# A change to a kernel

A Trainium2 kernel in raw Bass. Each change is traced through the code before it is run; then its result is given, and at the end why.

## The inputs

From the reference program:

~~~python
kernel_name = 'mk_lm_tower_d2_tok_ids4096_r4_f92cc0'
~~~

The reference program's inputs, by name, type and shape:

~~~text
x: int32 [8, 512]
L0_tok_embed_table: float32 [8000, 1024]
L0_tok_W1: float32 [4, 128, 256]
L0_tok_b1: float32 [4, 256]
L0_tok_W2: float32 [4, 256, 256]
L0_tok_b2: float32 [4, 256]
L0_tok_W3: float32 [4, 256, 1024]
L0_tok_b3: float32 [4, 1024]
L0_attn_bv_q: float32 [4, 256]
L0_attn_bv_k: float32 [4, 256]
L0_attn_bv_v: float32 [4, 256]
L0_ffn_base_W: float32 [1024, 1024]
L0_ffn_base_b: float32 [1024]
L0_ffn_router_W: float32 [15, 1024]
L0_ffn_router_b: float32 [15]
L0_ffn_A: float32 [8, 16, 1024]
L0_ffn_B: float32 [8, 1024, 16]
L0_ffn_expert_map: int32 [15]
L1_attn_w_down: float32 [128, 1024]
L1_attn_b_down: float32 [128]
L1_attn_w_up: float32 [1024, 128]
L1_attn_b_up: float32 [1024]
L1_attn_gate1: float32 []
L1_attn_hy_in_w: float32 [552, 128]
L1_attn_hy_conv_w: float32 [288, 1, 7]
L1_attn_hy_conv_b: float32 [288]
L1_attn_hy_dt_bias: float32 [4]
L1_attn_hy_A_log: float32 [4]
L1_attn_hy_D: float32 [4]
L1_attn_hy_fcD_w: float32 [4, 256]
L1_attn_hy_norm_w: float32 [256]
L1_attn_hy_out_w: float32 [128, 256]
L1_ffn_A: float32 [64, 16, 1024]
L1_ffn_B: float32 [64, 1024, 16]
L1_ffn_Wr: float32 [64, 1024]
~~~

## The kernel

This version passes the check below. Parts that the changes do not touch are left out, as marked.

~~~python
from contextlib import ExitStack
import numpy as np
import concourse.bass as bass
from concourse import mybir
F32 = mybir.dt.float32
F32R = mybir.dt.float32r
I32 = mybir.dt.int32
ACT = mybir.ActivationFunctionType
ALU = mybir.AluOpType
AX = mybir.AxisListType.X
ds = bass.ds
P = 128
B, T, D = 8, 512, 1024
TT = T // P
DC = D // P
N_TOK, CANVAS, E_POS, HID = 8000, 125, 4, 256
N_POS = CANVAS * E_POS
H, HD = 4, 256
HC = HD // P
NR, E0, R0 = 15, 8, 16
RA = NR + 1 + E0 * R0
DM, DIN, DST, NH, HDIM, DCONV = 128, 256, 16, 4, 64, 7
# ... lines 23 to 28 left out
NB = BF + NH
# ... lines 30 to 49 left out
        self.eng, self.sem, self.n = eng, sem, 0
# ... lines 51 to 57 left out
class Norm:
    def __init__(self, nc, ctx, name):
        sb = lambda n, s: ctx.enter_context(nc.sbuf_tensor(name + n, s, F32))
        self.stats, self.mean_var, self.var, self.rstd = sb("stats", [P, 2, 6]), sb("mv", [P, 2]), sb("var", [P, 1]), sb("rstd", [P, 1])
        self.scale, self.shift = sb("scale", [P, 1]), sb("shift", [P, 1])
        self.var_ready = ctx.enter_context(nc.semaphore(name + "var_ready"))
        self.rstd_ready = ctx.enter_context(nc.semaphore(name + "rstd_ready"))
    def rows(self, dve, chain, dst, src, n):
        dve.bn_stats(self.stats[:, 0, :], src[:, 0:D // 2])
        chain(dve.bn_stats(self.stats[:, 1, :], src[:, D // 2:D]))
        chain(dve.bn_aggr(self.mean_var[:], self.stats[:]))
        dve.tensor_scalar(self.var[:], self.mean_var[:, 1:2], EPS, None, ALU.add).then_inc(self.var_ready, 1)
        dve.wait_ge(self.rstd_ready, n + 1)
        return dve.tensor_scalar(dst, src, self.mean_var[:, 0:1], self.rstd[:, 0:1], ALU.subtract, ALU.mult)
    def with_residual(self, dve, chain, rows):
        dve.tensor_scalar(self.scale[:], self.rstd[:], 1.0, None, ALU.add)
        chain(dve.scalar_tensor_tensor(self.shift[:], self.mean_var[:, 0:1], -1.0, self.rstd[:], ALU.mult, ALU.mult))
        return dve.tensor_scalar(rows, rows, self.scale[:, 0:1], self.shift[:, 0:1], ALU.mult, ALU.add)
    def serve(self, pool, neg_half, n):
        pool.wait_ge(self.var_ready, n + 1)
        pool.tensor_tensor(self.rstd[:], self.var[:], neg_half[:], ALU.pow).then_inc(self.rstd_ready, 1)
def tables(nc, I, persist, W, scratch):
    ident, ids_emb, ids_pos = persist["ident"], persist["ids_emb"], persist["ids_pos"]
    baseH, baseL, qk, vb = W["baseH"], W["baseL"], W["qk"], W["vb"]
# ... lines 82 to 130 stand in the diff
            act.dma_start(W["lora_b"][:], I["lora_b"]).then_inc(const_ld, 16)
            act.dma_start(W["down"][:], I["w_down"].rearrange("(c p) n -> p c n", p=P)).then_inc(const_ld, 16)
            act.dma_start(W["b_down"][:], I["b_down"]).then_inc(const_ld, 16)
            act.dma_start(W["base_b"][:], I["base_b"].to_broadcast([P, D])).then_inc(const_ld, 16)
            act.dma_start(W["router_b"][:], I["router_b"].to_broadcast([P, NR])).then_inc(const_ld, 16)
            act.dma_start(W["emap_i"][:], I["expert_map"].to_broadcast([P, NR])).then_inc(const_ld, 16)
            for c in range(2):
# ... lines 138 to 155 stand in the diff
            pool.affine_select(out=ident[:], in_=ident[:], compare_op=ALU.not_equal, fill=1.0, base=0,
# ... lines 157 to 166 stand in the diff
            chain(dve.tensor_scalar(turns[:], turns[:], pos_in[:, 1:2], ROUND, ALU.add, ALU.add))
            chain(dve.tensor_scalar(turns[:], turns[:], -ROUND, None, ALU.add))
            chain(dve.scalar_tensor_tensor(ang[:], turns[:], -PI_A, ang[:], ALU.mult, ALU.add))
            chain(dve.scalar_tensor_tensor(ang[:], turns[:], -PI_B, ang[:], ALU.mult, ALU.add))
# ... lines 171 to 176 stand in the diff
            chain(dve.tensor_scalar(t2[:], idf[:], float(N_TOK + N_POS), None, ALU.is_ge))
            chain(dve.tensor_tensor(idf[:], idf[:], t0[:], ALU.add))
            chain(dve.tensor_scalar(t0[:], t1[:], -1.0, 1.0, ALU.mult, ALU.add))
            chain(dve.tensor_tensor(t0[:], t0[:], idf[:], ALU.mult))
# ... lines 181 to 205 stand in the diff
                dve.tensor_tensor(baseL[:, c, :], stage[:, c % 2, :], baseH[:, c, :].bitcast(F32),
# ... lines 207 to 229 stand in the diff
            for e in range(E0):
                last = dve.tensor_scalar(W["onehot"][:, e, :], W["emap"][:], float(e), None, ALU.is_equal)
            chain(last)
# ... lines 233 to 268 stand in the diff
        sb = lambda n, s, d=F32: ctx.enter_context(nc.sbuf_tensor(n, s, d))
# ... lines 270 to 276 stand in the diff
        room = nc.lookup_mloc(kT).addr
        x2HL = [nc.alloc_sbuf_tensor_at(f"x2_{k}", [P, DC, P], F32R, offset=room + k * D * 4) for k in range(4)]
        att = sb("att", [P, 2, TT, T])
        att_flat = att[:].rearrange("p a s t -> p (a s t)")
        x3 = [att_flat[:, k * D:(k + 1) * D] for k in range(2)]
        x3T = [att_flat[:, (2 + k) * D:(3 + k) * D].rearrange("p (c t) -> p c t", c=DC) for k in range(2)]
        xT_flat = xT[:].rearrange("p c t -> p (c t)")
        x2 = [xT_flat[:, k * D:(k + 1) * D] for k in range(2)]
        x2F = [xT_flat[:, (2 + k) * D:(3 + k) * D].rearrange("p (c t) -> p c t", c=DC) for k in range(2)]
        x2H, x2L = [x2HL[0][:], x2HL[2][:]], [x2HL[1][:], x2HL[3][:]]
        hres = sb("hres", [P, TT, D])
        hw, hwT = sb("hw", [P, E0 * R0]), sb("hwT", [P, P])
        lg, rep, ex, top = sb("lg", [P, NR]), sb("rep", [P, NR]), sb("ex", [P, NR]), sb("top", [P, 8])
        pr, w8 = sb("pr", [P, E0, NR]), sb("w8", [P, E0])
        nmax, esum, rinv = sb("nmax", [P, 1]), sb("esum", [P, 1]), sb("rinv", [P, 1])
        cur_emb, cur_pos = sb("cur_emb", [P, TT], I32), sb("cur_pos", [P, TT], I32)
        ps = lambda n, s: ctx.enter_context(nc.psum_tensor(n, s, F32))
        ptr = ps("ptr", [P, 2, 512])
# ... lines 295 to 301 stand in the diff
        ra_full, ra_free, nmax_ready, ex_ready = sem("ra_full"), sem("ra_free"), sem("nmax_ready"), sem("ex_ready")
        hw_ready, x3_ready, down_full, down_out = sem("hw_ready"), sem("x3_ready"), sem("down_full"), sem("down_out")
        res_ready, res_stored, vchain, h2_done = sem("res_ready"), sem("res_stored"), sem("vchain2"), sem("h2_done")
        out_half, x2F_ready = sem("out_half"), sem("x2F_ready")
        TRN = DC + 5 * TT
        block = ctx.enter_context(nc.Block())
        raw_ra, baseH, baseL, lora_b, down = W["raw_ra"], W["baseH"], W["baseL"], W["lora_b"], W["down"]
        @block.gpsimd
        def _(pool):
            neg_half = persist["neg_half"]
            def gather_tokens():
                for t in range(TT):
                    pool.indirect_dma_start(emb[:, t, :], None, I["embed"],
                                            bass.IndirectOffsetOnAxis(ap=cur_emb[:, t:t + 1], axis=0),
                                            bounds_check=N_TOK - 1, oob_is_err=False).then_inc(emb_part, 16)
            def gather_positions(i):
                pool.wait_ge(emb_part, i * 64 + 64)
                pool.sem_inc(gather_go, 1)
                for t in range(TT):
                    pool.indirect_dma_start(emb[:, t, :], None, scratch["pos"],
# ... lines 322 to 328 stand in the diff
            with pool.Fori(0, B) as b:
                norm.serve(pool, neg_half, b * NORMS + TT)
                pool.wait_ge(emb_used, b + 1)
                pool.sem_inc(gather_go, 1)
                pool.wait_ge(idx_ready, b + 2)
                pool.sem_inc(gather_go, 1)
                gather_tokens()
                norm.serve(pool, neg_half, b * NORMS + TT + 1)
                gather_positions(b + 1)
                for n in range(TT + 2, NORMS + TT):
                    norm.serve(pool, neg_half, b * NORMS + n)
        @block.sync
        def _(sp):
            with sp.Fori(0, B) as b:
                for t in range(TT):
                    sp.wait_ge(res_ready, b * TT + t + 1)
                    sp.dma_start(scratch["res"][ds(b, 1), t, :, :].rearrange("a p d -> (a p) d"),
# ... lines 346 to 348 left out
        def _(dve):
            chain = Chain(dve, vchain)
            def next_lists(i):
                dve.tensor_copy(cur_emb[:], persist["ids_emb"][:, ds(i * TT, TT)])
                dve.tensor_copy(cur_pos[:], persist["ids_pos"][:, ds(i * TT, TT)]).then_inc(idx_ready, 1)
            def norm1(i, t):
                if t == 0:
                    dve.wait_ge(emb_ready, i * 64 + 64)
                norm.rows(dve, chain, x1[:, t, :], emb[:, t, :], count()).then_inc(x1_ready, 1)
# ... lines 358 to 361 left out
            def scale_k(n0):
                for c in range(DC):
                    dve.wait_ge(tr_out, n0 + c + 3)
                    dve.tensor_scalar(kT[:, c, :], xT[:, c, :], W["qk"][:, c:c + 1], None, ALU.mult).then_inc(k_ready, 1)
# ... lines 366 to 370 left out
            with dve.Fori(0, B) as b:
                done[:] = [b * NORMS + TT, 0]
                next_lists(b + 1)
                def mask(h):
                    for s in range(TT):
                        dve.wait_ge(sc_sig, b * H * TT + h * TT + s + 3)
                        diag = att[:, h % 2, s, s * P:(s + 1) * P]
                        dve.tensor_tensor(diag, diag, causal[:], ALU.mult).then_inc(att_ready, 1)
                def add_head(h):
                    cols = slice(h * HD, (h + 1) * HD)
                    dve.wait_ge(out_full, b * (H + TT) + h + 1)
# ... lines 382 to 387 left out
                    dve.wait_ge(out_free, b * (H + TT) + h + 3)
                    chain(dve.tensor_tensor(acc, acc, emb[:, :, cols], ALU.add))
                def add_last_head(half):
# ... lines 391 to 393 left out
                    else:
                        dve.wait_ge(out_full, b * (H + TT) + h + 1)
                    ts, cols = slice(2 * half, 2 * half + 2), slice(h * HD, (h + 1) * HD)
# ... lines 397 to 399 left out
                    if half == 1:
                        dve.engine_nop().then_inc(out_free, 1)
                    chain(dve.tensor_tensor(acc, acc, emb[:, ts, cols], ALU.add))
                    if half == 1:
                        dve.engine_nop().then_inc(emb_used, 1)
# ... lines 405 to 412 left out
                def norm2(t):
                    norm.rows(dve, chain, x2[t % 2], hres[:, t, :], count()).then_inc(x2_ready, 1)
                    dve.tensor_tensor(hres[:, t, :], hres[:, t, :], W["base_b"][:], ALU.add).then_inc(h2_done, 1)
                def low_part(t):
                    dve.wait_ge(tr_out, b * TRN + DC + TR2[t] + 4)
                    dve.tensor_tensor(x2L[t % 2], x2F[t % 2], x2H[t % 2].bitcast(F32), ALU.subtract).then_inc(x2L_ready, 1)
                def route(t):
# ... lines 420 to 434 left out
                    dve.engine_nop().then_inc(hw_ready, 1)
                    dve.engine_nop().then_inc(ra_free, 1)
                def add_ffn(t):
                    dve.wait_ge(out_full, b * (H + TT) + H + t + 1)
                    dve.wait_ge(h2_done, b * TT + t + 1)
                    dve.tensor_tensor(hres[:, t, :], hres[:, t, :], pout[:, t % 2, :], ALU.add).then_inc(out_free, 1)
                    dve.wait_ge(out_free, b * (H + TT) + H + t + 3)
# ... lines 442 to 457 left out
        def _(act):
# ... lines 459 to 464 left out
            def take_x1(n0):
                for c in range(DC):
                    act.wait_ge(tr_full, n0 + c + 1)
                    act.activation(xT[:, c, :], ptr[:, (TR1 + c) % 2, :], ACT.Copy).then_inc(tr_out, 1)
            take_x1(0)
            with act.Fori(0, B) as b:
                for h in range(H):
                    if h >= 2:
                        act.wait_ge(out_full, b * (H + TT) + h - 1)
                    for s in range(TT):
                        k = h * TT + s
                        act.wait_ge(sc_full, b * H * TT + k + 1)
                        act.activation(att[:, h % 2, s, s * P:T], psc[:, k % 2, 0:T - s * P], ACT.Sigmoid,
                                       scale=4.0 * HD ** -0.5).then_inc(sc_sig, 1)
                def take2(t):
                    n0 = DC + TR2[t]
                    src = [ptr[:, (n0 + g) % 2, :].rearrange("p (c t) -> p c t", c=DC // 2) for g in range(2)]
                    half = [slice(g * DC // 2, (g + 1) * DC // 2) for g in range(2)]
                    for g in range(2):
                        act.wait_ge(tr_full, b * TRN + n0 + g + 1)
                        act.activation(x2F[t % 2][:, half[g], :], src[g], ACT.Copy).then_inc(x2F_ready, 1)
                    for g in range(2):
                        act.activation(x2H[t % 2][:, half[g], :], src[g], ACT.Copy).then_inc(tr_out, 1)
                def take3(t):
                    for g in range(2):
                        n = DC + TR3[t] + g
                        act.wait_ge(tr_full, b * TRN + n + 1)
                        src = ptr[:, n % 2, :].rearrange("p (c t) -> p c t", c=DC // 2)
                        act.activation(x3T[t % 2][:, g * DC // 2:(g + 1) * DC // 2, :], src, ACT.Copy).then_inc(tr_out, 1)
                take2(0)
                for t in range(TT):
                    act.wait_ge(nmax_ready, b * TT + t + 1)
                    act.activation(ex[:], lg[:], ACT.Exp, bias=nmax[:, 0:1], accum_out=esum[:, 0:1]).then_inc(ex_ready, 1)
# ... lines 498 to 501 left out
                    act.activation(hwT[:], ptr[:, n % 2, 0:P], ACT.Copy).then_inc(tr_out, 1)
# ... lines 503 to 507 left out
                act.activation(persist["xm"][:, ds(b, T, B)], psc[:, 1, :], ACT.Gelu,
                               bias=W["b_down"][:, 0:1]).then_inc(down_out, 1)
        @block.tensor
        def _(pe):
# ... lines 512 to 519 left out
            with pe.Fori(0, B) as b:
# ... lines 521 to 523 left out
                def scores(h):
                    pe.wait_ge(k_ready, b * DC + HC * (h + 1))
                    for s in range(TT):
                        k = h * TT + s
                        pe.wait_ge(sc_sig, b * H * TT + k + 1)
# ... lines 529 to 534 left out
                def attn_out(h):
                    pe.wait_ge(att_ready, b * H * TT + (h + 1) * TT)
                    pe.wait_ge(out_free, b * (H + TT) + h + 1)
# ... lines 538 to 552 left out
                def turn(src, n0):
                    for g in range(2):
                        dst = bank(n0 + g)
# ... lines 556 to 568 left out
                def base(t):
                    pe.wait_ge(out_free, b * (H + TT) + H + t + 1)
# ... lines 571 to 580 left out
                def turn_hw(t):
                    pe.wait_ge(hw_ready, b * TT + t + 1)
                    dst = bank(DC + TRW[t])
                    pe.transpose(dst[:, 0:P], hw[:], ident[:]).then_inc(tr_full, 1)
# ... lines 585 to 616 left out
def hydra(nc, I, persist, scratch):
    ident = persist["ident"]
    with ExitStack() as ctx:
        sb = lambda n, s, d=F32: ctx.enter_context(nc.sbuf_tensor(n, s, d))
        sem = lambda n: ctx.enter_context(nc.semaphore(n))
# ... lines 622 to 628 left out
        bias = sb("bias", [P, NB])
# ... lines 630 to 636 left out
        before = sb("before", [P, DCONV - 1 + B, BF])
# ... lines 638 to 650 left out
        py, po = ps("py", [P, 2, 512]), ps("po", [P, 2, 512])
        cur_ready = sem("cur_ready")
        w_ld, w_ready, w_half = sem("hw_ld"), sem("hw_ready2"), sem("w_half")
# ... lines 654 to 666 left out
        def spread_tiles(eng, k, tiles):
            mask = block_mask[:].rearrange("p (a n) -> p a n", a=1).broadcast_to([P, NH, P])
            for n in tiles:
                src = mixT[k][:, n, :].rearrange("p (a t h) -> p h a t", a=1, h=NH).broadcast_to([P, NH, 16, B])
# ... lines 671 to 682 left out
        def _(sp):
            for dst, name in ((in_w[:], "in_z"), (conv_in[:], "in_x"), (bcdt_w[:], "in_bcdt"), (conv_bx[:], "conv_bx"),
                              (conv_x[:], "conv_x"), (norm_w[:], "hy_norm")):
                sp.dma_start(dst, I[name]).then_inc(w_ld, 16)
            sp.dma_start(bias[:], I["hy_bias"].to_broadcast([P, NB])).then_inc(w_ld, 16)
            sp.dma_start(conv_bc[:].rearrange("p c k -> p (c k)"), I["conv_bc"].to_broadcast([P, DCONV * DTB])).then_inc(w_ld, 16)
            sp.dma_start(fcd[:], I["fcd"].rearrange("(c p) n -> p c n", p=P)).then_inc(w_ld, 16)
            sp.dma_start(out_w[:], I["hy_out"].rearrange("(c p) n -> p c n", p=P)).then_inc(w_ld, 16)
            sp.dma_start(a_half[:], I["a_log"].to_broadcast([P, 2 * NH])).then_inc(w_ld, 16)
            sp.dma_start(gate[:, 0:1], I["gate1"].to_broadcast([P, 1])).then_inc(w_ld, 16)
            def bounce(i, k):
                sp.wait_ge(mix_ready, i + 1)
                sp.dma_start(scratch["mix"][ds(i * P, P), :], mix[k][:].rearrange("p s c -> p (s c)")).then_inc(mix_st[k], 16)
# ... lines 696 to 742 left out
        def _(act):
            act.wait_ge(w_ld, 16 * NW)
            act.wait_ge(w_ready, 1)
            act.activation(a_half[:], a_half[:], ACT.Exp, scale=0.5).then_inc(w_ready, 1)
# ... lines 747 to 751 left out
            def take_x(i, k, blk):
                if blk == 0:
                    awaited(act, xc_ready, i)
                for c in range(2):
                    act.wait_ge(cv_full, i * 8 + 2 * blk + c + 1)
                    cols = slice(blk * 512, (blk + 1) * 512)
                    act.activation(xraw[:, c, cols], pcv[:, c, :], ACT.Copy)
                    act.activation(xs[k][:, c, cols], pcv[:, c, :], ACT.Copy, scale=conv_x[:, c, DCONV - 1:DCONV]).then_inc(cv_out, 1)
# ... lines 760 to 762 left out
            def silu_x(i, k):
                act.wait_ge(xc_ready, i + 1)
                for c in range(2):
                    act.activation(xs[k][:, c, :], xs[k][:, c, :], ACT.Silu, bias=conv_bx[:, c:c + 1]).then_inc(xs_ready, 1)
# ... lines 767 to 770 left out
            def take_rows(i):
                act.wait_ge(t_full, i + 1)
                act.activation(before[:, DCONV - 1:, :], pst[:, 0, 0:B * BF].rearrange("p (s n) -> p s n", s=B), ACT.Copy).then_inc(t_out, 1)
# ... lines 774 to 776 left out
            def take_gates(i, k):
                act.wait_ge(g_full, i + 1)
                act.activation(rows[k][:, :, BF:NB], pst[:, 1, 0:B * NH].rearrange("p (s n) -> p s n", s=B), ACT.Copy).then_inc(g_out, 1)
            def take_xrows(i, k, half):
                for n in (2 * half, 2 * half + 1):
                    act.wait_ge(xr_full, i * 4 + n + 1)
                    act.activation(xrow[k][:, 2 * n:2 * n + 2, :],
                                   pst[:, n % 2, :].rearrange("p (a c) -> p a c", a=2), ACT.Copy).then_inc(xr_out, 1)
# ... lines 785 to 787 left out
            def root(i, blk):
                act.wait_ge(o_full, i * 2 + blk + 1)
                act.activation(rs[:], po[:, 1, :], ACT.Ln, bias=eps_col[:, 0:1], scale=1.0 / DIN).then_inc(log_ready, 1)
                act.wait_ge(log_ready, i * 2 + blk + 1)
                act.activation(rs[:], rs[:], ACT.Exp, scale=-0.5).then_inc(rs_ready, 1)
            def soft(i):
                act.wait_ge(u_ready, i + 1)
                act.activation(u[:], u[:], ACT.Exp).then_inc(ln_ready, 1)
                act.wait_ge(ln_ready, i * 2 + 1)
                act.activation(ln1[:], u[:], ACT.Ln, bias=1.0).then_inc(ln_ready, 1)
            def decays(i):
                act.wait_ge(dec_in, i + 1)
                act.activation(dec[:], dec[:], ACT.Exp, scale=-1.0).then_inc(dec_ready, 1)
# ... lines 801 to 840 left out
        def _(dve):
            chain = Chain(dve, vchain)
            dve.wait_ge(w_ld, 16 * NW)
# ... lines 844 to 875 left out
            def softplus(i, k):
                raw = raw_dt(k)
                dve.wait_ge(ln_ready, i * 2 + 2)
                chain(dve.tensor_scalar(pol[:], u[:], -1.0 / 6, None, ALU.mult))
                for coef in (1.0 / 5, -1.0 / 4, 1.0 / 3, -1.0 / 2, 1.0):
                    chain(dve.scalar_tensor_tensor(pol[:], pol[:], coef, u[:], ALU.add, ALU.mult))
                chain(dve.tensor_tensor(pol[:], pol[:], ln1[:], ALU.subtract))
                chain(dve.scalar_tensor_tensor(pol[:], u[:], 0.0625, pol[:], ALU.is_lt, ALU.mult))
                chain(dve.tensor_tensor(pol[:], pol[:], ln1[:], ALU.add))
                chain(dve.scalar_tensor_tensor(dt[:], raw, 0.0, pol[:], ALU.max, ALU.add))
                ah = a_half[:].rearrange("p (a h) -> p a h", a=1).broadcast_to([P, B, 2 * NH])
                chain(dve.tensor_tensor(dec[:], dt[:], ah, ALU.mult))
                chain(dve.scalar_tensor_tensor(dec[:], dec[:], 1e18, ah, ALU.min, ALU.mult))
                dve.tensor_scalar(dec[:], dec[:], 200.0, None, ALU.min).then_inc(dec_in, 1)
# ... lines 890 to 897 left out
            def mixing(i, k):
# ... lines 899 to 913 left out
                dve.tensor_tensor(flat[:, 0:B * B:B + 1, :], r[:, :, BF:NB], bias[:, BF:NB].rearrange("p (a h) -> p a h", a=1)
                                  .broadcast_to([P, B, NH]), ALU.add).then_inc(mix_ready, 1)
# ... lines 916 to 918 left out
            def convolve(i, k):
                dve.wait_ge(xraw_ready, i + 1)
                for d in range(1, DCONV):
                    for c in range(2):
                        acc = xs[k][:, c, :].rearrange("p (q s) -> p q s", s=B)[:, :, d:B]
                        src = xraw[:, c, :].rearrange("p (q s) -> p q s", s=B)[:, :, 0:B - d]
# ... lines 925 to 927 left out
                dve.engine_nop().then_inc(xc_ready, 1)
            def gated(i, k, blk):
                dve.wait_ge(y_full, i * 2 + blk + 1)
                cols = slice(blk * 512, (blk + 1) * 512)
                dve.tensor_tensor(yz[:], py[:], zs[k][:, :, cols], ALU.mult).then_inc(yz_ready, 1)
# ... lines 933 to 971 left out
        def _(pe):
            pe.wait_ge(w_ld, 16 * NW)
# ... lines 974 to 992 left out
            def project_gates(i, k):
                pe.wait_ge(xs_ready, i * 2 + 2)
                for s in range(B):
                    dst = pst[:, 1, s * NH:(s + 1) * NH]
# ... lines 997 to 1071 left out
def experts(nc, I, persist, scratch, out):
    ident, neg_half, xm = persist["ident"], persist["neg_half"], persist["xm"]
    KR = KE * RANK
    with ExitStack() as ctx:
        sb = lambda n, s, d=F32: ctx.enter_context(nc.sbuf_tensor(n, s, d))
        sem = lambda n: ctx.enter_context(nc.semaphore(n))
# ... lines 1078 to 1091 left out
        w_ld, stage_ld, stage_used, stage_high = sem("ew_ld"), [sem(f"estage{k}") for k in range(4)], sem("estage_used"), sem("estage_high")
# ... lines 1093 to 1116 left out
        def _(sp):
            for n, (src, _, _, c) in enumerate(chunks):
                if n >= TT:
                    sp.wait_ge(stage_used, n - TT + 1)
                sp.dma_start(h[:, n % TT, :], src[c * P:(c + 1) * P, :]).then_inc(stage_ld[n % TT], 16)
            def load(t):
                if t.exists:
                    awaited(sp, out_st[t.k], 16 * t.i)
                    sp.dma_start(h[:, t.k, :], scratch["res"][at(t.i), t.k, :, :].rearrange("a p d -> (a p) d")).then_inc(res_ld[t.k], 16)
# ... lines 1126 to 1140 left out
        def _(pool):
            def bias(t):
# ... lines 1143 to 1149 left out
            pool.wait_ge(w_ld, 48)
# ... lines 1151 to 1153 left out
        def _(act):
            act.dma_start(wr[:], I["wr"].rearrange("(c p) n -> p c n", p=P)).then_inc(w_ld, 16)
            act.dma_start(up[:], I["w_up"]).then_inc(w_ld, 16)
            act.dma_start(b_up[:], I["b_up"].to_broadcast([P, D])).then_inc(w_ld, 16)
            for n, (_, high, _, c) in enumerate(chunks):
                act.wait_ge(stage_ld[n % TT], 16 * (n // TT + 1))
                act.activation(high[:, c, :], h[:, n % TT, :], ACT.Copy).then_inc(stage_high, 1)
            def take_mid(t):
                if t.exists:
                    awaited(act, up_full, 2 * t.n - 2)
                    act.activation(mid[:, t.k % 2, :], xm[:, ds(t.i + t.k * P * B, P, B)], ACT.Copy).then_inc(mid_ready, 1)
            def step(t):
                if t.after(-1).exists:
                    last = t.after(-1)
                    for g in range(2):
                        act.wait_ge(t6_full, 2 * last.n + g + 1)
                        act.activation(gH[:, 4 * g:4 * g + 4, :], ptr[:, g, :].rearrange("p (c t) -> p c t", c=4), ACT.Copy).then_inc(t6_high, 1)
                if t.exists:
                    act.wait_ge(nmax_ready, t.n + 1)
                    act.activation(ex[:], sc[:], ACT.Exp, bias=nmax[:, 0:1]).then_inc(ex_ready, 1)
                take_mid(t.after(2))
                if t.after(1).exists:
                    nxt = t.after(1)
                    src = [ptr[:, g, :].rearrange("p (c t) -> p c t", c=4) for g in range(2)]
                    for g in range(2):
                        act.wait_ge(t5_full, 2 * nxt.n + g + 1)
                        act.activation(xF[:, 4 * g:4 * g + 4, :], src[g], ACT.Copy).then_inc(xF_ready, 1)
                    for g in range(2):
                        act.activation(xH[:, 4 * g:4 * g + 4, :], src[g], ACT.Copy).then_inc(t5_out, 1)
# ... lines 1183 to 1185 left out
        def _(dve):
            chain = Chain(dve, vchain)
            for n, (_, high, low, c) in enumerate(chunks):
                dve.wait_ge(stage_high, n + 1)
                dve.tensor_tensor(low[:, c, :], h[:, n % TT, :], high[:, c, :].bitcast(F32), ALU.subtract).then_inc(stage_used, 1)
# ... lines 1191 to 1197 left out
            def gates(t):
                dve.wait_ge(sc_full, t.n + 1)
                chain(dve.tensor_copy(sc[:], psc[:, 0:KE]))
                dve.engine_nop().then_inc(sc_used, 1)
# ... lines 1202 to 1219 left out
            def step(t):
# ... lines 1221 to 1225 left out
                if last.exists:
                    for g in range(2):
                        dve.wait_ge(t6_high, 2 * last.n + g + 1)
                        dve.tensor_tensor(gL[:, 4 * g:4 * g + 4, :], ptr[:, g, :].rearrange("p (c t) -> p c t", c=4),
                                          gH[:, 4 * g:4 * g + 4, :].bitcast(F32), ALU.subtract).then_inc(t6_low, 1)
# ... lines 1231 to 1234 left out
                if nxt.exists:
                    dve.wait_ge(t5_out, 2 * nxt.n + 2)
                    dve.tensor_tensor(xL[:], xF[:], xH[:].bitcast(F32), ALU.subtract).then_inc(xL_ready, 1)
# ... lines 1238 to 1245 left out
        def _(pe):
            pe.wait_ge(w_ld, 48)
# ... lines 1248 to 1298 left out
def at(i):
    return slice(i, i + 1) if isinstance(i, int) else ds(i, 1)
def program(nc, I, out, stages=4, dbg=None):
    with ExitStack() as ctx:
        sb = lambda n, s, d=F32: ctx.enter_context(nc.sbuf_tensor(n, s, d))
        persist = {"ident": sb("ident", [P, P]), "causal": sb("causal", [P, P]), "xm": sb("xm", [P, T * B]), "neg_half": sb("neg_half", [P, 1]),
                   "ids_emb": sb("ids_emb", [P, (B + 1) * TT], I32), "ids_pos": sb("ids_pos", [P, (B + 1) * TT], I32)}
        scratch = {"pos": nc.dram_tensor("pos_rows", [N_POS, D], F32).ap(),
                   "res": nc.dram_tensor("residual", [B, TT, P, D], F32).ap(),
                   "mix": nc.dram_tensor("mixing", [2 * T, B * B * NH], F32).ap()}
        with ExitStack() as wctx:
            wb = lambda n, s, d=F32: wctx.enter_context(nc.sbuf_tensor(n, s, d))
            W = {"baseH": wb("baseH", [P, DC, D], F32R), "baseL": wb("baseL", [P, DC, D], F32R),
# ... lines 1312 to 1318 stand in the diff
            hydra(nc, I, persist, scratch)
        if dbg:
            dbg(nc, persist, scratch)
        if stages >= 4:
            experts(nc, I, persist, scratch, out)
def layout(inputs):
    a = {k: np.asarray(v) for k, v in inputs.items()}
    f = np.float32
    half = P // 2
    freq = np.exp(np.arange(half, dtype=f) * f(-np.log(100.0) / (half - 1))).astype(f)
    pos_const = np.zeros((P, 2 + N_POS), f)
    pos_const[:, 0] = np.concatenate([freq, freq])
    pos_const[half:, 1] = 0.25
    pos_const[:, 2:] = np.arange(N_POS, dtype=f)
    ids = np.zeros((P, (B + 1) * TT), np.int32)
    ids[:, :B * TT] = a["x"].reshape(B * TT, P).T
    row = lambda v: np.ascontiguousarray(v.reshape(1, -1))
    con = np.ascontiguousarray
    ra_w = np.zeros((D, RA), f)
    ra_w[:, :NR] = a["L0_ffn_router_W"].T
    ra_w[:, NR + 1:] = a["L0_ffn_A"].reshape(E0 * R0, D).T
    b12 = np.stack([a["L0_tok_b1"], a["L0_tok_b2"]], 1).reshape(E_POS * 2, 2, P)
    return {
# ... lines 1342 to 1348 stand in the diff
        "in_z": con(a["L1_attn_hy_in_w"][:DIN].T), "in_x": con(a["L1_attn_hy_in_w"][DIN:2 * DIN].T),
        "in_bcdt": con(a["L1_attn_hy_in_w"][2 * DIN:].T),
        "conv_bx": con(a["L1_attn_hy_conv_b"][:DIN].reshape(2, P).T),
        "hy_bias": con(np.concatenate([a["L1_attn_hy_conv_b"][DIN:]] + [a["L1_attn_hy_dt_bias"]] * 2 + [a["L1_attn_hy_D"]]).reshape(1, NB)),
        "hy_norm": con(a["L1_attn_hy_norm_w"].reshape(2, P).T),
        "conv_x": con(a["L1_attn_hy_conv_w"][:DIN, 0, :].reshape(2, P, DCONV).transpose(1, 0, 2)),
        "conv_bc": con(a["L1_attn_hy_conv_w"][DIN:, 0, :].reshape(1, -1)), "fcd": con(a["L1_attn_hy_fcD_w"].T),
        "hy_out": con(a["L1_attn_hy_out_w"].T), "a_log": con(np.concatenate([a["L1_attn_hy_A_log"]] * 2).reshape(1, -1)),
        "gate1": con(a["L1_attn_gate1"].reshape(1, 1)),
        "ea_w": con(a["L1_ffn_A"].transpose(2, 1, 0).reshape(D, RANK * KE)),
        "eb_w": con(a["L1_ffn_B"].transpose(2, 0, 1).reshape(RANK * KE, D)),
        "wr": con(a["L1_ffn_Wr"].T), "w_up": con(a["L1_attn_w_up"].T), "b_up": row(a["L1_attn_b_up"]),
        "w_down": con(a["L1_attn_w_down"].T), "b_down": a["L1_attn_b_down"].reshape(P, 1),
    }
def kernel(**inputs):
# ... lines 1364 to 1367 left out
    I = {k[3:]: nc.dram_tensor(k, v.shape, mybir.dt.from_np(v.dtype), kind="ExternalInput").ap() for k, v in arrays.items()}
# ... lines 1369 to 1371 left out
~~~

## The check

Each version is built for the chip and then run in the instruction-level simulator with its race detector on. The run must end, and the outputs must be finite and agree with the reference within bounds. A version can fail by a data race, a semaphore race, a deadlock, NaN or inf, wrong values, a read of memory that it has not written, or a refusal by the build. The simulator fills memory that was never written with NaN and refuses most reads of bytes that still belong to an earlier tile.

## Change 1, to the kernel above

~~~diff
--- before.py
+++ after.py
@@ -82,49 +82,52 @@
     with ExitStack() as ctx:
         sb = lambda n, s, d=F32: ctx.enter_context(nc.sbuf_tensor(n, s, d))
         sem = lambda n: ctx.enter_context(nc.semaphore(n))
+        NE = E_POS
         pos_in = sb("pos_in", [P, 2 + N_POS])
         ang = sb("ang", [P, N_POS])
         turns = sb("turns", [P, N_POS])
-        w1, w2, w3 = sb("w1", [P, HID]), sb("w2", [P, 2, HID]), sb("w3", [P, 2, D])
-        b12, b3 = sb("b12", [P, 2 * E_POS, 2]), sb("b3", [CANVAS, D])
-        h1, h2 = sb("h1", [P, 2, CANVAS]), sb("h2", [P, 2, CANVAS])
-        absx, lnx = sb("absx", [P, 2, CANVAS]), sb("lnx", [P, 2, CANVAS])
-        posrow = sb("posrow", [CANVAS, D])
+        w1, w2, w3 = sb("w1", [P, NE, HID]), sb("w2", [P, NE, 2, HID]), sb("w3", [P, NE, 2, D])
+        b12, b3, pick = sb("b12", [P, 2 * NE, 2]), sb("b3", [NE, D]), sb("pick", [NE, N_POS])
+        h1, h2 = sb("h1", [P, 2, N_POS]), sb("h2", [P, 2, N_POS])
+        room = [sb(f"room{k}", [P, D]) for k in range(2)]
+        absx, lnx = (room[k][:, 0:2 * N_POS].rearrange("p (c n) -> p c n", c=2) for k in range(2))
+        posrow = [room[k][0:CANVAS, :] for k in range(2)]
         stage = sb("stage", [P, 2, D])
-        bq, bk, bv = sb("bq", [P, H, HD]), sb("bk", [P, H, HD]), sb("bv", [P, H, HD])
-        sgn, alpha = sb("sgn", [P, H, HD]), sb("alpha", [P, H])
+        bv, sgn, alpha = sb("bv", [P, H, HD]), sb("sgn", [P, H, HD]), sb("alpha", [P, H])
+        bqk, sqk = sb("bqk", [P, 2 * DC]), sb("sqk", [P, 2 * DC])
+        aqk, mean_w = sb("aqk", [P, 2 * H]), sb("mean_w", [P, P])
         idf, t0, t1, t2 = (sb(n, [P, (B + 1) * TT]) for n in ("idf", "t0", "t1", "t2"))
         ids = sb("ids", [P, (B + 1) * TT], I32)
         ph = ctx.enter_context(nc.psum_tensor("ph", [P, 2, 512], F32))
-        pp = ctx.enter_context(nc.psum_tensor("pp", [P, 2, 512], F32))
-        pq = ctx.enter_context(nc.psum_tensor("pq", [P, 2, 512], F32))
-        in_ld, const_ld, stage_ld = sem("in_ld"), sem("const_ld"), [sem("stage_ld0"), sem("stage_ld1")]
-        w_ld, pos_st = sem("w_ld"), sem("pos_st")
+        pp = [ctx.enter_context(nc.psum_tensor(f"pp{k}", [P, 2, 512], F32)) for k in range(2)]
+        pq = ctx.enter_context(nc.psum_tensor("pq", [P, 512], F32))
+        pos_ld, in_ld, const_ld, stage_ld = sem("pos_ld"), sem("in_ld"), sem("const_ld"), [sem("stage_ld0"), sem("stage_ld1")]
+        w_ld, w3_ld, pos_st = [sem("w1_ld"), sem("w2_ld")], [sem(f"w3_ld{e}") for e in range(NE)], [sem("pos_st0"), sem("pos_st1")]
         stage_used, ident_done = sem("stage_used"), sem("ident_done")
-        ang_ready, sin_ready = sem("ang_ready"), sem("sin_ready")
+        ang_ready, sin_ready, ids_ready = sem("ang_ready"), sem("sin_ready"), sem("ids_ready")
         h_full, h_pre, h_exp, h_ready = sem("h_full"), sem("h_pre"), sem("h_exp"), sem("h_ready")
         pos_full, pos_ready = sem("pos_full"), sem("pos_ready")
-        qk_row, qk_full = sem("qk_row"), sem("qk_full")
+        abs_ready, mean_full = sem("abs_ready"), sem("mean_full")
         vchain = sem("vchain")
         block = ctx.enter_context(nc.Block())
         @block.sync
         def _(sp):
-            sp.dma_start(pos_in[:], I["pos_const"]).then_inc(in_ld, 16)
+            sp.dma_start(pos_in[:], I["pos_const"]).then_inc(pos_ld, 16)
+            sp.dma_start(w1[:], I["W1"].rearrange("e p n -> p e n")).then_inc(w_ld[0], 16)
+            sp.dma_start(b12[:], I["b12"]).then_inc(in_ld, 16)
             sp.dma_start(ids[:], I["ids"]).then_inc(in_ld, 16)
-            sp.dma_start(b12[:], I["b12"]).then_inc(in_ld, 16)
-            for t, name in ((bq, "bv_q"), (bk, "bv_k"), (bv, "bv_v")):
-                sp.dma_start(t[:].rearrange("p h d -> p (h d)"), I[name].to_broadcast([P, D])).then_inc(in_ld, 16)
-            for e in range(E_POS):
-                if e:
-                    sp.wait_ge(pos_full, 2 * e)
-                    sp.wait_ge(pos_ready, e)
-                sp.dma_start(w1[:], I["W1"][e]).then_inc(w_ld, 16)
-                sp.dma_start(w2[:], I["W2"][e].rearrange("(c p) n -> p c n", p=P)).then_inc(w_ld, 16)
-                sp.dma_start(w3[:], I["W3"][e].rearrange("(c p) n -> p c n", p=P)).then_inc(w_ld, 16)
-                sp.dma_start(b3[:], I["b3"][e:e + 1, :].to_broadcast([CANVAS, D])).then_inc(w_ld, 16)
-                sp.wait_ge(pos_ready, e + 1)
-                sp.dma_start(scratch["pos"][e * CANVAS:(e + 1) * CANVAS, :], posrow[:]).then_inc(pos_st, 16)
-            sp.wait_ge(pos_st, 16 * E_POS)
+            sp.dma_start(bqk[:], I["bind_qk"]).then_inc(in_ld, 16)
+            sp.dma_start(b3[:], I["b3"]).then_inc(in_ld, 16)
+            sp.dma_start(pick[:], I["pick"]).then_inc(in_ld, 16)
+            sp.dma_start(w2[:].rearrange("p e c n -> p (e c) n"), I["W2"].rearrange("e (c p) n -> p (e c) n", p=P)).then_inc(w_ld[1], 16)
+            sp.dma_start(bv[:].rearrange("p h d -> p (h d)"), I["bv_v"].to_broadcast([P, D])).then_inc(in_ld, 16)
+            for e in range(NE):
+                sp.dma_start(w3[:, e], I["W3"][e].rearrange("(c p) n -> p c n", p=P)).then_inc(w3_ld[e], 16)
+            for e in range(NE):
+                sp.wait_ge(pos_ready, 2 * e + 2)
+                sp.dma_start(scratch["pos"][e * CANVAS:(e + 1) * CANVAS, :], posrow[e % 2]).then_inc(pos_st[e % 2], 16)
+            for k in range(2):
+                sp.wait_ge(pos_st[k], 16 * NE // 2)
         @block.scalar
         def _(act):
             act.dma_start(W["raw_ra"][:], I["ra_w"].rearrange("(c p) n -> p c n", p=P)).then_inc(const_ld, 16)
@@ -138,18 +141,29 @@
                 act.dma_start(stage[:, c, :], I["base_w"][c * P:(c + 1) * P, :]).then_inc(stage_ld[c % 2], 16)
             act.wait_ge(ang_ready, 1)
             act.activation(ang[:], ang[:], ACT.Sin).then_inc(sin_ready, 1)
-            for s in range(2 * E_POS):
-                act.wait_ge(h_pre, s + 1)
-                act.activation(lnx[:], absx[:], ACT.Exp).then_inc(h_exp, 1)
-                act.wait_ge(h_exp, 2 * s + 1)
-                act.activation(lnx[:], lnx[:], ACT.Ln, bias=1.0).then_inc(h_exp, 1)
-            for c in range(2, DC):
+            def fetch_base(c):
                 act.wait_ge(stage_used, c - 1)
                 act.dma_start(stage[:, c % 2, :], I["base_w"][c * P:(c + 1) * P, :]).then_inc(stage_ld[c % 2], 16)
+            for s in range(2):
+                act.wait_ge(h_pre, s + 1)
+                act.activation(lnx, absx, ACT.Exp).then_inc(h_exp, 1)
+                act.wait_ge(h_exp, 2 * s + 1)
+                act.activation(lnx, lnx, ACT.Ln, bias=1.0).then_inc(h_exp, 1)
+            for e in range(NE):
+                fetch_base(2 + e)
+                act.wait_ge(pos_full, 2 * e + 1)
+                if e >= 2:
+                    act.wait_ge(pos_st[e % 2], 16)
+                elif e == 0:
+                    act.wait_ge(h_ready, 2)
+                act.activation(posrow[e % 2][:, 0:512], pp[e % 2][0:CANVAS, 0, :], ACT.Copy).then_inc(pos_ready, 1)
+            for c in range(2 + NE, DC):
+                fetch_base(c)
             act.wait_ge(const_ld, 16 * 7)
         @block.gpsimd
         def _(pool):
             pool.memset(persist["neg_half"][:], -0.5)
+            pool.memset(mean_w[:], 1.0 / HD)
             pool.memset(ident[:], 0.0).then_inc(ident_done, 1)
             pool.memset(persist["causal"][:], 1.0).then_inc(ident_done, 1)
             pool.wait_ge(ident_done, 2)
@@ -157,10 +171,15 @@
                                pattern=[[-1, P]], channel_multiplier=1).then_inc(ident_done, 1)
             pool.affine_select(out=persist["causal"][:], in_=persist["causal"][:], compare_op=ALU.is_ge, fill=0.0,
                                base=0, pattern=[[1, P]], channel_multiplier=-1).then_inc(ident_done, 1)
+            pool.wait_ge(ids_ready, 1)
+            for t in range(TT):
+                pool.indirect_dma_start(W["emb"][:, t, :], None, I["embed"],
+                                        bass.IndirectOffsetOnAxis(ap=ids_emb[:, t:t + 1], axis=0),
+                                        bounds_check=N_TOK - 1, oob_is_err=False).then_inc(W["emb_part"], 16)
         @block.vector
         def _(dve):
             chain = Chain(dve, vchain)
-            dve.wait_ge(in_ld, 16 * 6)
+            dve.wait_ge(pos_ld, 16)
             chain(dve.tensor_scalar(turns[:], pos_in[:, 2:], 1.0 / CANVAS, float(CANVAS), ALU.mult, ALU.mult))
             chain(dve.tensor_scalar(ang[:], turns[:], pos_in[:, 0:1], None, ALU.mult))
             chain(dve.tensor_scalar(turns[:], ang[:], INV2PI, None, ALU.mult))
@@ -171,6 +190,7 @@
             chain(dve.tensor_scalar(turns[:, 0:1], pos_in[:, 1:2], float(2 * np.pi), None, ALU.mult))
             chain(dve.tensor_scalar(ang[:], ang[:], turns[:, 0:1], None, ALU.add))
             dve.tensor_scalar(ang[:], ang[:], 3.1415925, -3.1415925, ALU.min, ALU.max).then_inc(ang_ready, 1)
+            dve.wait_ge(in_ld, 16 * 6)
             chain(dve.tensor_copy(idf[:], ids[:]))
             chain(dve.tensor_scalar(t0[:], idf[:], 0.0, float(N_TOK), ALU.is_lt, ALU.mult))
             chain(dve.tensor_scalar(t1[:], idf[:], float(N_TOK), None, ALU.is_ge))
@@ -181,25 +201,44 @@
             chain(dve.tensor_tensor(t1[:], t1[:], t2[:], ALU.subtract))
             chain(dve.scalar_tensor_tensor(t0[:], t1[:], float(SKIP), t0[:], ALU.mult, ALU.add))
             chain(dve.tensor_copy(ids_emb[:], t0[:]))
+            dve.engine_nop().then_inc(ids_ready, 1)
             chain(dve.tensor_scalar(t0[:], idf[:], -float(N_TOK), None, ALU.add))
             chain(dve.tensor_tensor(t0[:], t0[:], t1[:], ALU.mult))
             chain(dve.tensor_scalar(t1[:], t1[:], -float(SKIP), float(SKIP), ALU.mult, ALU.add))
             chain(dve.tensor_tensor(t0[:], t0[:], t1[:], ALU.add))
             chain(dve.tensor_copy(ids_pos[:], t0[:]))
-            for src, dst in ((bq, bq), (bk, bk), (bv, vb)):
-                chain(dve.tensor_reduce(alpha[:], src[:], AX, ALU.add, apply_absolute_value=True))
-                chain(dve.tensor_scalar(alpha[:], alpha[:], 1.0 / HD, None, ALU.mult))
-                chain(dve.tensor_scalar(sgn[:], src[:], 0.0, 2.0, ALU.is_ge, ALU.mult))
-                for h in range(H):
-                    last = dve.tensor_scalar(sgn[:, h, :], sgn[:, h, :], -1.0, alpha[:, h:h + 1], ALU.add, ALU.mult)
-                    chain(last)
-                chain(dve.tensor_tensor(sgn[:], sgn[:], src[:], ALU.subtract))
-                chain(dve.tensor_tensor(dst[:], sgn[:], src[:], ALU.add))
-            dve.tensor_tensor(bq[:], bq[:], bk[:], ALU.mult).then_inc(qk_row, 1)
-            dve.wait_ge(ident_done, 4)
-            for n in range(2):
-                dve.wait_ge(qk_full, n + 1)
-                chain(dve.tensor_copy(qk[:, 4 * n:4 * n + 4], pq[:, n, 0:512:P]))
+            def softplus(s, h):
+                dve.wait_ge(h_full, s + 1)
+                for e in range(NE):
+                    own = slice(e * CANVAS, (e + 1) * CANVAS)
+                    for c in range(2):
+                        last = dve.tensor_scalar(h[:, c, own], ph[:, c, own], b12[:, 2 * e + s, c:c + 1], None, ALU.add)
+                chain(last)
+                dve.scalar_tensor_tensor(absx, h[:], -1.0, h[:], ALU.mult, ALU.min).then_inc(h_pre, 1)
+                chain(dve.tensor_scalar(h[:], h[:], 0.0, None, ALU.max))
+                dve.wait_ge(h_exp, 2 * s + 2)
+                dve.tensor_tensor(h[:], h[:], lnx, ALU.add).then_inc(h_ready, 1)
+            softplus(0, h1)
+            chain(dve.scalar_tensor_tensor(sqk[:], bqk[:], -1.0, bqk[:], ALU.mult, ALU.max))
+            dve.engine_nop().then_inc(abs_ready, 1)
+            chain(dve.tensor_reduce(alpha[:], bv[:], AX, ALU.add, apply_absolute_value=True))
+            chain(dve.tensor_scalar(alpha[:], alpha[:], 1.0 / HD, None, ALU.mult))
+            chain(dve.tensor_scalar(sgn[:], bv[:], 0.0, 2.0, ALU.is_ge, ALU.mult))
+            for h in range(H):
+                last = dve.tensor_scalar(sgn[:, h, :], sgn[:, h, :], -1.0, alpha[:, h:h + 1], ALU.add, ALU.mult)
+            chain(last)
+            chain(dve.tensor_tensor(sgn[:], sgn[:], bv[:], ALU.subtract))
+            chain(dve.tensor_tensor(vb[:], sgn[:], bv[:], ALU.add))
+            dve.wait_ge(mean_full, 1)
+            chain(dve.tensor_copy(aqk[:], pq[:, 0:2 * DC:HC]))
+            chain(dve.tensor_tensor(aqk[:], aqk[:], pq[:, 1:2 * DC:HC], ALU.add))
+            chain(dve.tensor_scalar(sqk[:], bqk[:], 0.0, 2.0, ALU.is_ge, ALU.mult))
+            by_head = lambda t: t[:].rearrange("p (h c) -> p h c", c=HC)
+            both = aqk[:].rearrange("p (h a) -> p h a", a=1).broadcast_to([P, 2 * H, HC])
+            chain(dve.scalar_tensor_tensor(by_head(sqk), by_head(sqk), -1.0, both, ALU.add, ALU.mult))
+            chain(dve.tensor_tensor(sqk[:], sqk[:], bqk[:], ALU.subtract))
+            chain(dve.tensor_tensor(sqk[:], sqk[:], bqk[:], ALU.add))
+            chain(dve.tensor_tensor(qk[:], sqk[:, 0:DC], sqk[:, DC:2 * DC], ALU.mult))
             def split_base(c):
                 dve.wait_ge(stage_ld[c % 2], 16 * (c // 2 + 1))
                 chain(dve.tensor_copy(baseH[:, c, :], stage[:, c % 2, :]))
@@ -207,23 +246,14 @@
                                   ALU.subtract).then_inc(stage_used, 1)
             split_base(0)
             split_base(1)
-            for e in range(E_POS):
-                for layer, h in ((0, h1), (1, h2)):
-                    s = 2 * e + layer
-                    dve.wait_ge(h_full, s + 1)
-                    for c in range(2):
-                        chain(dve.tensor_scalar(h[:, c, :], ph[:, c, 0:CANVAS], b12[:, 2 * e + layer, c:c + 1], None, ALU.add))
-                    dve.scalar_tensor_tensor(absx[:], h[:], -1.0, h[:], ALU.mult, ALU.min).then_inc(h_pre, 1)
-                    chain(dve.tensor_scalar(h[:], h[:], 0.0, None, ALU.max))
-                    dve.wait_ge(h_exp, 2 * s + 2)
-                    dve.tensor_tensor(h[:], h[:], lnx[:], ALU.add).then_inc(h_ready, 1)
-                dve.wait_ge(w_ld, 64 * (e + 1))
+            softplus(1, h2)
+            for e in range(NE):
+                split_base(2 + e)
                 dve.wait_ge(pos_full, 2 * e + 2)
-                if e:
-                    dve.wait_ge(pos_st, 16 * e)
-                chain(dve.tensor_tensor(posrow[:, 0:512], pp[0:CANVAS, 0, :], b3[:, 0:512], ALU.add))
-                dve.tensor_tensor(posrow[:, 512:D], pp[0:CANVAS, 1, :], b3[:, 512:D], ALU.add).then_inc(pos_ready, 1)
-            for c in range(2, DC):
+                if e >= 2:
+                    dve.wait_ge(pos_st[e % 2], 16)
+                dve.tensor_copy(posrow[e % 2][:, 512:D], pp[e % 2][0:CANVAS, 1, :]).then_inc(pos_ready, 1)
+            for c in range(2 + NE, DC):
                 split_base(c)
             dve.wait_ge(const_ld, 16 * 7)
             chain(dve.tensor_copy(W["emap"][:], W["emap_i"][:]))
@@ -233,36 +263,35 @@
             dve.wait_ge(stage_used, DC)
         @block.tensor
         def _(pe):
+            own = lambda e: slice(e * CANVAS, (e + 1) * CANVAS)
+            pe.wait_ge(sin_ready, 1)
+            pe.wait_ge(w_ld[0], 16)
+            for e in range(NE):
+                for c in range(2):
+                    last = pe.matmul(ph[:, c, own(e)], w1[:, e, c * P:(c + 1) * P], ang[:, own(e)], start=True, stop=True)
+            last.then_inc(h_full, 1)
+            pe.wait_ge(abs_ready, 1)
             pe.wait_ge(ident_done, 4)
-            pe.wait_ge(qk_row, 1)
-            row = bq[:].rearrange("p h d -> p (h d)")
-            for c in range(DC):
-                last = pe.transpose(pq[:, c // 4, (c % 4) * P:(c % 4 + 1) * P], row[:, c * P:(c + 1) * P], ident[:])
-                if c % 4 == 3:
-                    last.then_inc(qk_full, 1)
-            pe.wait_ge(sin_ready, 1)
-            for e in range(E_POS):
-                pe.wait_ge(w_ld, 64 * (e + 1))
-                if e:
-                    pe.wait_ge(h_ready, 2 * e)
-                for c in range(2):
-                    last = pe.matmul(ph[:, c, 0:CANVAS], w1[:, c * P:(c + 1) * P], ang[:, e * CANVAS:(e + 1) * CANVAS],
-                                     start=True, stop=True)
-                last.then_inc(h_full, 1)
-                pe.wait_ge(h_ready, 2 * e + 1)
+            pe.matmul(pq[:, 0:2 * DC], mean_w[:], sqk[:], start=True, stop=True).then_inc(mean_full, 1)
+            pe.wait_ge(h_ready, 1)
+            pe.wait_ge(w_ld[1], 16)
+            for e in range(NE):
                 for c in range(2):
                     for k in range(2):
-                        last = pe.matmul(ph[:, c, 0:CANVAS], w2[:, k, c * P:(c + 1) * P], h1[:, k, :],
+                        last = pe.matmul(ph[:, c, own(e)], w2[:, e, k, c * P:(c + 1) * P], h1[:, k, own(e)],
                                          start=k == 0, stop=k == 1)
-                last.then_inc(h_full, 1)
-                pe.wait_ge(h_ready, 2 * e + 2)
-                if e:
-                    pe.wait_ge(pos_ready, e)
+            last.then_inc(h_full, 1)
+            pe.wait_ge(h_ready, 2)
+            pe.wait_ge(in_ld, 16 * 6)
+            for e in range(NE):
+                pe.wait_ge(w3_ld[e], 16)
+                if e >= 2:
+                    pe.wait_ge(pos_ready, 2 * e - 2)
                 for n in range(2):
+                    cols = slice(n * 512, (n + 1) * 512)
                     for k in range(2):
-                        last = pe.matmul(pp[0:CANVAS, n, :], h2[:, k, :], w3[:, k, n * 512:(n + 1) * 512],
-                                         start=k == 0, stop=k == 1)
-                    last.then_inc(pos_full, 1)
+                        pe.matmul(pp[e % 2][0:CANVAS, n, :], h2[:, k, own(e)], w3[:, e, k, cols], start=k == 0, stop=False)
+                    pe.matmul(pp[e % 2][0:CANVAS, n, :], pick[:, own(e)], b3[:, cols], start=False, stop=True).then_inc(pos_full, 1)
 def attend(nc, I, persist, W, scratch):
     ident, causal = persist["ident"], persist["causal"]
     with ExitStack() as ctx:
@@ -270,7 +299,7 @@
         sem = lambda n: ctx.enter_context(nc.semaphore(n))
         norm = Norm(nc, ctx, "a_")
         NORMS = 3 * TT
-        emb = sb("emb", [P, TT, D])
+        emb, emb_part = W["emb"], W["emb_part"]
         x1 = sb("x1", [P, TT, D])
         xT = sb("xT", [P, DC, T])
         kT = sb("kT", [P, DC, T])
@@ -295,7 +324,7 @@
         psc = ps("psc", [P, 2, 512])
         pout = ps("pout", [P, 2, D])
         gather_go = sem("gather_go")
-        idx_ready, emb_part, emb_ready, emb_used = sem("idx_ready"), sem("emb_part"), sem("emb_ready"), sem("emb_used")
+        idx_ready, emb_ready, emb_used = sem("idx_ready"), sem("emb_ready"), sem("emb_used")
         x1_ready, tr_full, tr_out = sem("x1_ready"), sem("tr_full"), sem("tr_out")
         k_ready, sc_full, sc_sig, att_ready = sem("k_ready"), sem("sc_full"), sem("sc_sig"), sem("att_ready")
         out_full, out_free, x2_ready, x2L_ready = sem("out_full"), sem("out_free"), sem("x2_ready"), sem("x2L_ready")
@@ -322,7 +351,6 @@
                                             bass.IndirectOffsetOnAxis(ap=cur_pos[:, t:t + 1], axis=0),
                                             bounds_check=N_POS - 1, oob_is_err=False).then_inc(emb_ready, 16)
             pool.wait_ge(idx_ready, 1)
-            gather_tokens()
             gather_positions(0)
             for t in range(TT):
                 norm.serve(pool, neg_half, t)
@@ -1312,7 +1340,8 @@
                  "raw_ra": wb("raw_ra", [P, DC, RA]), "lora_b": wb("lora_b", [P, D]), "down": wb("down", [P, DC, DM]),
                  "b_down": wb("b_down", [P, 1]), "base_b": wb("base_b", [P, D]), "router_b": wb("router_b", [P, NR]),
                  "emap_i": wb("emap_i", [P, NR], I32), "emap": wb("emap", [P, NR]), "onehot": wb("onehot", [P, E0, NR]),
-                 "qk": wb("qk", [P, DC]), "vb": wb("vb", [P, H, HD])}
+                 "qk": wb("qk", [P, DC]), "vb": wb("vb", [P, H, HD]),
+                 "emb": wb("emb", [P, TT, D]), "emb_part": wctx.enter_context(nc.semaphore("emb_part"))}
             tables(nc, I, persist, W, scratch)
             attend(nc, I, persist, W, scratch)
         if stages >= 3:
@@ -1342,7 +1371,8 @@
         "pos_const": pos_const, "ids": ids, "embed": a["L0_tok_embed_table"],
         "W1": a["L0_tok_W1"], "W2": a["L0_tok_W2"], "W3": a["L0_tok_W3"], "b3": a["L0_tok_b3"],
         "b12": con(b12.transpose(2, 0, 1)),
-        "bv_q": row(a["L0_attn_bv_q"]), "bv_k": row(a["L0_attn_bv_k"]), "bv_v": row(a["L0_attn_bv_v"]),
+        "bind_qk": con(np.concatenate([a["L0_attn_bv_q"].reshape(DC, P).T, a["L0_attn_bv_k"].reshape(DC, P).T], 1)),
+        "bv_v": row(a["L0_attn_bv_v"]), "pick": np.repeat(np.eye(E_POS, dtype=f), CANVAS, 1),
         "base_w": con(a["L0_ffn_base_W"].T), "base_b": row(a["L0_ffn_base_b"]), "ra_w": ra_w,
         "router_b": row(a["L0_ffn_router_b"]), "expert_map": row(a["L0_ffn_expert_map"]),
         "lora_b": con(a["L0_ffn_B"].transpose(0, 2, 1).reshape(E0 * R0, D)),
~~~

### Trace

1. Hunks in order.
   - tables() buffers: w1, w2, w3, h1, h2 are widened to all four position experts. New names are pick, room[0..1] (absx, lnx and posrow are views of them), bqk, sqk, aqk and mean_w. PSUM is ph 2 banks, pp[0], pp[1] 2 each, pq 1. Semaphores pos_ld, w_ld[2], w3_ld[4], pos_st[2], ids_ready, abs_ready and mean_full are new.
   - sync: all loads go up front, then four stores from posrow[e % 2] gated on pos_ready.
   - scalar: two wide softplus passes, fetch_base(2+e), and half of each posrow copied with a pos_ready increment.
   - gpsimd: mean_w memset, and the first embedding gathers into W["emb"].
   - vector: ids_ready, softplus(), binarised q/k in column form, and the other half of posrow with a pos_ready increment.
   - tensor: batched layers, a mean matmul, and the bias through pick.
   - attend(): emb and emb_part come from W, and the first gather_tokens() is removed.
   - program() and layout(): W entries, bind_qk, pick.

2. Space, in bytes per partition.
   - persist: 512+512+16384+4+144+144 = 17700.
   - W: baseH+baseL 65536, raw_ra 4608, four 4096 items (lora_b, down, base_b, vb) 16384, small 4+60·3+480+32 = 696, emb 16384; total 103608.
   - tables: pos_in 2008, ang and turns 4000, w1 4096, w2 8192, w3 32768, b12 64, b3 4096, pick 2000, h1+h2 8000, room 8192, stage 8192, bv+sgn 8192, alpha 16, bqk+sqk 128, aqk 32, mean_w 512, idf/t0/t1/t2/ids 720; total 91208.
   - Sum 212516. The Trainium skill's SBUF page gives 224 − 16 ≈ 208 KiB usable, about 212,800, so about 300 bytes remain. Rounding each tensor to 32 bytes adds about 252 and still fits; rounding to 64 would add about 860 and would not. The allocator's rounding is not printed, so a small risk of refusal stays open.

3. PSUM is 2+2+2+1 = 7 banks of 8. ph[:, c, own(3)] ends at column 500, inside 512. Is a finished slice damaged by the next start=True in that bank? Only bits are cleared, and each (e, c) group of layer 2 runs k=0 then k=1 before another group starts in its bank. Data survives.

4. Bias matmul: pick[:, own(e)] is [4, 125], b3[:, cols] is [4, 512], both from partition 0, output 125 rows. np.repeat(eye(4), 125, 1) puts a one in row e for columns own(e), so b3[e] is added. The group is k=0 start, k=1, then pick with stop. Right.

5. in_ld receives b12, ids, bqk, b3, pick and bv: six, and the waits ask for 96. pos_in is guarded by pos_ld 16, w1 by w_ld[0], w2 by w_ld[1], and w3[:, e] by its own w3_ld[e]. No shared partial count exists there.

6. Softplus sharing. `act.wait_ge(h_pre, 2)` precedes the second write of lnx; the DVE add that reads lnx comes earlier in DVE's queue than the op that increments h_pre to 2. DVE's second write of absx follows its own wait for h_exp 2, after Exp has read it. PE's layer 2 waits h_ready 1, after all DVE reads of ph.

7. Reuse of room as posrow. ACT at e=0 waits `h_ready, 2`, so the last lnx read is over before room[0] or room[1] is overwritten. DVE's half follows its wait for h_exp 4, so Exp has finished with absx. The overlay is closed.

8. q/k: bqk column j holds channels j·128 to j·128+127; HC = 2 adjacent columns make a head. mean_w of 1/256 sums |b| over partitions, and pq's even and odd columns are added: the mean over 256. PE waits ident_done 4, so Pool's preceding mean_w memset is covered in Pool's stream. sqk is rewritten only after mean_full 1. The formula matches the row version, including subtract-then-add.

9. First gather: ids_emb is written through chain and then ids_ready is incremented. Four gathers add 64 to emb_part; attend's gather_positions(0) waits 64, later 128 and so on. emb lies in W, so no attend tensor takes its bytes. The removed gather_tokens() is accounted for.

10. pos_ready has two incrementers: ACT `...pp[e % 2][0:CANVAS, 0, :], ACT.Copy).then_inc(pos_ready, 1)` and DVE `dve.tensor_copy(posrow[e % 2][:, 512:D], ...).then_inc(pos_ready, 1)`. SP's first wait is `pos_ready, 2`. Must the two increments be ACT e=0 and DVE e=0?

11. ACT's second trip, e=1: fetch_base(3) waits stage_used 2, supplied by split_base(0) and split_base(1), both before DVE's loop. Then pos_full 3. No pos_st wait applies (e < 2). PE's e=1 has no pos_ready wait either, only w3_ld[1]. Hence nothing ties ACT's e=1 increment to DVE's e=0 copy.

12. DVE's first trip needs split_base(2), whose stage load ACT issues in e=0, and then pos_full 2. If that DMA is slow, ACT copies e=0 and e=1, pos_ready is 2, and SP stores posrow[0] while columns 512:1024 hold old absx bytes or are being written. So `sp.wait_ge(pos_ready, 2)` can be met by {ACT0, ACT1} as well as {ACT0, DVE0}.

13. PE's e=2 has the same fault: `pe.wait_ge(pos_ready, 2 * e - 2)` = 2 can pass on two ACT increments, letting PE reach pp[0] while DVE has yet to read pp[0] bank 1. Does fetch_base close it? At e=1 the demand is stage_used 2; only e=2's fetch_base(4) demands 3, and even that comes from split_base(2), before DVE's copy. It does not close.

14. Later trips: ACT e=2 waits pos_st[0] 16, after SP's first store, which already rests on the ambiguous wait. At e=1 SP waits 4, again a sum of two unordered streams. In a typical schedule DVE's e=0 copy probably lands before pos_full 3, so values may come out right by timing, with no ordering behind them.

15. Deadlock check: fetch_base(2+e) needs stage_used e+1, and DVE's split_base(2+e) needs that load; by trip e, DVE has released e+2. PE's e=3 needs pos_ready 4, reachable from trips 0 and 1. No cycle.

16. Weighing: arithmetic, layout and overlays hold, and space is tight but appears to fit. The fault met first is pos_ready, counted by two engines that nothing orders against each other, with SP and PE waiting on the sum. The data races on posrow and pp[0] are its consequences and need a particular schedule; the ambiguity of the wait itself is present on all. The forecast is a semaphore race.

Verdict before the run: it fails with a semaphore race (chance of passing: 14 in 100).

### Result

The version failed with a semaphore race.

~~~text
SemaphoreRace: Activation (I-104) increments semaphore 124:pos_ready from 2 to 3 and is not ordered after SP (I-66)'s wait for it >= 2, which can be met by DVE (I-274) (incremented it to 2) and also by this update: on hardware the wait may pass after either.
~~~

## Trying a fix

Steps 10 to 13 found this. SP (I-66) waits for 2; Activation (I-104), raising 124:pos_ready from 2 to 3, can stand in for DVE (I-274), which raised it to 2. Separate counts repair SP's wait and the like slip in PE's reuse wait.

~~~diff
--- before.py
+++ after.py
@@ -107,5 +107,5 @@
         ang_ready, sin_ready, ids_ready = sem("ang_ready"), sem("sin_ready"), sem("ids_ready")
         h_full, h_pre, h_exp, h_ready = sem("h_full"), sem("h_pre"), sem("h_exp"), sem("h_ready")
-        pos_full, pos_ready = sem("pos_full"), sem("pos_ready")
+        pos_full, pos_ready = sem("pos_full"), [sem("pos_ready0"), sem("pos_ready1")]
         abs_ready, mean_full = sem("abs_ready"), sem("mean_full")
         vchain = sem("vchain")
@@ -125,5 +125,6 @@
                 sp.dma_start(w3[:, e], I["W3"][e].rearrange("(c p) n -> p c n", p=P)).then_inc(w3_ld[e], 16)
             for e in range(NE):
-                sp.wait_ge(pos_ready, 2 * e + 2)
+                for n in range(2):
+                    sp.wait_ge(pos_ready[n], e + 1)
                 sp.dma_start(scratch["pos"][e * CANVAS:(e + 1) * CANVAS, :], posrow[e % 2]).then_inc(pos_st[e % 2], 16)
             for k in range(2):
@@ -157,5 +158,5 @@
                 elif e == 0:
                     act.wait_ge(h_ready, 2)
-                act.activation(posrow[e % 2][:, 0:512], pp[e % 2][0:CANVAS, 0, :], ACT.Copy).then_inc(pos_ready, 1)
+                act.activation(posrow[e % 2][:, 0:512], pp[e % 2][0:CANVAS, 0, :], ACT.Copy).then_inc(pos_ready[0], 1)
             for c in range(2 + NE, DC):
                 fetch_base(c)
@@ -253,5 +254,5 @@
                 if e >= 2:
                     dve.wait_ge(pos_st[e % 2], 16)
-                dve.tensor_copy(posrow[e % 2][:, 512:D], pp[e % 2][0:CANVAS, 1, :]).then_inc(pos_ready, 1)
+                dve.tensor_copy(posrow[e % 2][:, 512:D], pp[e % 2][0:CANVAS, 1, :]).then_inc(pos_ready[1], 1)
             for c in range(2 + NE, DC):
                 split_base(c)
@@ -287,5 +288,6 @@
                 pe.wait_ge(w3_ld[e], 16)
                 if e >= 2:
-                    pe.wait_ge(pos_ready, 2 * e - 2)
+                    for n in range(2):
+                        pe.wait_ge(pos_ready[n], e - 1)
                 for n in range(2):
                     cols = slice(n * 512, (n + 1) * 512)
~~~

Each count now rises on one engine only. SP's e + 1 requires both halves of row e, and PE's e - 1 requires both copies out of the pp pair used two trips before. The waits add no cycle: trips 0 and 1 supply PE's trips 2 and 3. One more semaphore is needed and no SBUF. A fault that the first one hid, perhaps in the early gather carried into attend(), is the main remaining risk. Chance of passing: 81 in 100.

The patched version passed the check.

The run confirms that the build takes the split counts and that no check fails; the patched version was not run on a chip. The patch cures the fault: each half of a row has its own count, and SP and PE wait for exactly the two copies that they need. It gives up no part of the change. PE's two waits were not tested alone, so the run does not prove that hunk by itself.

## Why change 1 failed

The rule of the race detector decides: an increment that a wait did not count, but by which the wait can also be met, must be ordered after the wait, or after the increments that the wait counted. ACT's copy at e=1, whose increment SP's first wait did not have to count, is ordered neither after that wait nor after DVE's copy at e=0.

Before the change, DVE alone incremented `pos_ready`, once per expert and after both halves, so `e + 1` named one event.

A chip could be harmed (not run): the Trainium skill's architecture page says engines run in parallel and synchronize only through semaphores. SP could store `posrow[0]` before its right half is written.

The trace in hindsight. Steps 10 to 12 decided it.

Step 12 is inexact in "columns 512:1024 hold old absx bytes": `absx` covers `0:2 * N_POS`, 1000 columns, so 512:1000 hold them and 1000:1024 were never written.

Step 13's second fault, PE at e=2 waiting for 2, is real in the code though the message does not name it; the patched version waits for `e - 1` on each engine's count and lacks it.

The space total recounts to 212516, leaving about 300 bytes. The build went through, which settles step 2's doubt about rounding. Step 9 leans on `Chain`, whose body is left out.

To carry over. When a change lets two engines increment one semaphore across several trips, check whether one engine can run a trip ahead and meet the waiter's sum alone. Give each engine its own count, or give each slot its own where the slot is reused only behind the waiter's release, or order the early increment after the wait or after the increments that the wait counts.
